# A change to a kernel

A Trainium2 kernel in Tile for eight cores. Each change is traced through the code before it is run; then its result is given, and at the end why.

## The inputs

From the reference program:

~~~python
kernel_name = 'mk_adj_preln_d2_adj_512_76e627'
~~~

The reference program's inputs, by name, type and shape, before any split over the cores:

~~~text
x: bfloat16 [4096, 512]
adj: bfloat16 [4096, 4096]
L0_gnn_W: bfloat16 [512, 512]
L1_gnn_weight: bfloat16 [512, 512]
L1_gnn_bias: bfloat16 [512]
L1_gnn_node_w: bfloat16 [512, 1]
L1_gnn_edge_w: bfloat16 [512, 512]
~~~

## The kernel

This version passes the check below.

~~~python
from concourse import bass, mybir, masks
AF = mybir.ActivationFunctionType
OP = mybir.AluOpType
AX = mybir.AxisListType
BF = mybir.dt.bfloat16
F32 = mybir.dt.float32
NB = 4
CLIP = 0.99999988079071044921875
ZMAX = 8.31776618957519531250
LNSET = "natural_log_exp_and_others"
def input_shard_spec():
    c = ("core_a", "core_b", "hbm")
    return {"x": (c, None), "adj": (c, None)}
def kernel(tc, ins, outs):
    nc = tc.nc
    x, adj, out = ins["x"], ins["adj"], outs[0]
    with (
        tc.sbuf_pool(name="st", bufs=1) as st,
        tc.sbuf_pool(name="wk", bufs=1) as wk,
        tc.sbuf_pool(name="ov", bufs=1) as ov,
        tc.psum_pool(name="ps", bufs=1) as ps,
        tc.tile_pool(name="dr", bufs=1, space=bass.MemoryType.DRAM) as dr,
    ):
        xs = st.tile([128, NB, 512], BF, name="xs")
        w0 = ov.tile([128, 4, 512], BF, name="w0", offset=20480)
        we = st.tile([128, 4, 512], BF, name="we")
        w1 = st.tile([128, 4, 512], BF, name="w1")
        nw = st.tile([128, 512], BF, name="nw")
        bi = st.tile([128, 512], BF, name="bi")
        ab = [st.tile([128, 8, NB, 128], BF, name="ab%d" % b) for b in range(NB)]
        idb = st.tile([128, 128], BF, name="idb")
        idf = st.tile([128, 128], F32, name="idf")
        onf = st.tile([128, 128], F32, name="onf")
        cst = st.tile([128, 2], F32, name="cst")
        heA = [st.tile([128, 8, 512], BF, name="heA%d" % b) for b in range(NB)]
        supA = [st.tile([128, 8, 514], BF, name="supA%d" % b) for b in range(NB)]
        x2 = [st.tile([128, 512], F32, name="x2_%d" % b) for b in range(NB)]
        heS = [st.tile([128, 512], BF, name="heS%d" % b) for b in range(NB)]
        supS = [st.tile([128, 514], BF, name="supS%d" % b) for b in range(NB)]
        at = [ov.tile([128, 32, 128], BF, name="at%d" % b, offset=b * 8192) for b in range(NB)]
        xA = [ov.tile([128, 8, 516], BF, name="xA%d" % k, offset=32768 + k * 8256) for k in range(NB)]
        oD = [dr.tile([1024, 512], BF, name="oD%d" % b) for b in range(NB)]
        nc.sync.dma_start(out=xs[:], in_=x.rearrange("(k p) d -> p k d", p=128))
        nc.sync.dma_start(out=w0[:], in_=ins["L0_gnn_W"].rearrange("(k p) d -> p k d", p=128))
        for b in range(NB):
            nc.sync.dma_start(out=ab[b][:].rearrange("p r k c -> p (r k c)"), in_=adj[b * 128:(b + 1) * 128, :])
        nc.sync.dma_start(out=we[:], in_=ins["L1_gnn_edge_w"].rearrange("(k p) d -> p k d", p=128))
        nc.sync.dma_start(out=w1[:], in_=ins["L1_gnn_weight"].rearrange("(k p) d -> p k d", p=128))
        nc.sync.dma_start(out=nw[:], in_=ins["L1_gnn_node_w"][:, :].rearrange("d o -> o d").broadcast_to([128, 512]))
        nc.sync.dma_start(out=bi[:], in_=ins["L1_gnn_bias"][:].unsqueeze(0).broadcast_to([128, 512]))
        masks.make_identity(nc, idb[:])
        masks.make_identity(nc, idf[:])
        nc.vector.memset(onf[:], 1.0)
        nc.vector.memset(cst[:, 0:1], 1e-5)
        nc.vector.memset(cst[:, 1:2], 1.0)
        eps, one = cst[:, 0:1], cst[:, 1:2]
        nc.scalar.preload_act_table_set(LNSET)
        def small(name, n=1, bufs=2):
            return wk.tile([128, n], F32, name=name, tag=name, bufs=bufs)
        def tr_ps(name):
            return ps.tile([128, 1024], BF, name=name, tag="tr", bufs=2)
        def acc_ps(name):
            return ps.tile([128, 512], F32, name=name, tag="acc", bufs=4)
        def mm_ps(name):
            return ps.tile([128, 512], F32, name=name, tag="mm", bufs=2)
        shared = [t[:] for t in (*xA, *heA, *supA, *oD)]
        with tc.collective(replica_groups=[list(range(8))], shared_outs=shared, sems=16) as cc:
            sx, sh, ss, so = (cc.sems[4 * i:4 * i + 4] for i in range(4))
            def gather(dst, src, sem, pat="R p f -> S p R f"):
                n = cc.remote_dma_broadcast_einops(dst, src, remote_sem=sem, repeat=pat)
                cc.wait_inc(sem, n, acquire=[dst])
            mv = small("mv", 2 * NB, 1)
            hh = small("hh", NB, 1)
            qq = small("qq", NB, 1)
            mxp = []
            for k in range(NB):
                s6 = small("s6", 6)
                nc.vector.bn_stats(s6[:], xs[:, k, :])
                nc.vector.bn_aggr(mv[:, 2 * k:2 * k + 2], s6[:])
                h = wk.tile([128, 512], BF, name="h", tag="h", bufs=2)
                nc.vector.tensor_scalar(h[:], xs[:, k, :], mv[:, 2 * k:2 * k + 1], 0.0, op0=OP.subtract, op1=OP.max)
                tp = tr_ps("tpx")
                for d in range(4):
                    nc.tensor.transpose(tp[:, d * 128:(d + 1) * 128], h[:, d * 128:(d + 1) * 128], idb[:])
                hT = wk.tile([128, 512], BF, name="hT", tag="hT", bufs=2)
                nc.vector.tensor_copy(hT[:], tp[:, 0:512])
                jk = wk.tile([128, 512], BF, name="jk", tag="jk", bufs=1)
                nc.vector.tensor_tensor_reduce(jk[:], h[:], h[:], 1.0, 0.0, OP.mult, OP.add, accum_out=hh[:, k:k + 1])
                mp = acc_ps("mxp")
                for d in range(4):
                    nc.tensor.matmul(mp[:], hT[:, d * 128:(d + 1) * 128], w0[:, d, :], start=d == 0, stop=d == 3)
                jk2 = wk.tile([128, 512], BF, name="jk2", tag="jk2", bufs=1)
                nc.scalar.activation(jk2[:], mp[:], AF.Square, accum_out=qq[:, k:k + 1])
                mxp.append(mp)
            vv = mv[:].rearrange("p (k t) -> p k t", t=2)[:, :, 1]
            lnv = small("lnv0", NB, 1)
            nc.scalar.activation(lnv[:], vv, AF.Ln, bias=eps)
            r2 = small("r2", NB, 1)
            nc.scalar.activation(r2[:], lnv[:], AF.Exp, scale=-1.0)
            rs = small("rs0", NB, 1)
            nc.scalar.activation(rs[:], lnv[:], AF.Exp, scale=-0.5)
            xn2 = small("xn2", NB, 1)
            nc.vector.tensor_mul(xn2[:], hh[:], r2[:])
            nc.vector.tensor_scalar_max(xn2[:], xn2[:], 1e-20)
            lx = small("lx", NB, 1)
            nc.scalar.activation(lx[:], xn2[:], AF.Ln)
            cx = small("cx", NB, 1)
            nc.scalar.activation(cx[:], lx[:], AF.Exp, scale=0.5)
            nc.vector.tensor_scalar_min(cx[:], cx[:], CLIP)
            l1 = small("l1", NB, 1)
            l2 = small("l2", NB, 1)
            nc.scalar.activation(l1[:], cx[:], AF.Ln, bias=one)
            nc.scalar.activation(l2[:], cx[:], AF.Ln, bias=one, scale=-1.0)
            ar = small("ar", NB, 1)
            nc.vector.tensor_sub(ar[:], l1[:], l2[:])
            mn2 = small("mn2", NB, 1)
            nc.vector.tensor_mul(mn2[:], qq[:], r2[:])
            nc.vector.tensor_scalar_max(mn2[:], mn2[:], 1e-20)
            lm = small("lm", NB, 1)
            nc.scalar.activation(lm[:], mn2[:], AF.Ln)
            rmn = small("rmn", NB, 1)
            nc.scalar.activation(rmn[:], lm[:], AF.Exp, scale=-0.5)
            rat = small("rat", NB, 1)
            nc.vector.tensor_sub(rat[:], lm[:], lx[:])
            nc.scalar.activation(rat[:], rat[:], AF.Exp, scale=0.5)
            yy = small("yy", NB, 1)
            nc.vector.scalar_tensor_tensor(yy[:], rat[:], 0.5, ar[:], op0=OP.mult, op1=OP.mult)
            th = small("th", NB, 1)
            nc.scalar.activation(th[:], yy[:], AF.Tanh)
            nc.vector.scalar_tensor_tensor(th[:], mn2[:], 1e-20, th[:], op0=OP.is_gt, op1=OP.mult)
            ga = small("ga", NB, 1)
            nc.vector.tensor_mul(ga[:], th[:], th[:])
            nc.vector.tensor_scalar(ga[:], ga[:], -0.5, 0.5, op0=OP.mult, op1=OP.add)
            nc.vector.reciprocal(ga[:], ga[:])
            nc.vector.tensor_scalar_max(ga[:], ga[:], 1e-15)
            gm = small("gm", NB, 1)
            nc.vector.tensor_scalar_add(gm[:], ga[:], -1.0)
            cf = small("cf", NB, 1)
            nc.vector.tensor_mul(cf[:], ga[:], th[:])
            nc.vector.tensor_mul(rmn[:], rmn[:], rs[:])
            nc.vector.tensor_mul(cf[:], cf[:], rmn[:])
            for k in range(NB):
                sx_k = ov.tile([128, 516], BF, name="xsend%d" % k, offset=24576 + k * 1056)
                nc.vector.tensor_scalar_mul(sx_k[:, 0:256], mxp[k][:, 0:256], cf[:, k:k + 1])
                nc.scalar.mul(sx_k[:, 260:516], mxp[k][:, 256:512], cf[:, k:k + 1])
                nc.vector.tensor_copy(sx_k[:, 256:257], gm[:, k:k + 1])
                nc.vector.tensor_sub(sx_k[:, 257:258], gm[:, k:k + 1], sx_k[:, 256:257])
                nc.vector.memset(sx_k[:, 258:260], 1.0)
                gather(xA[k][:], sx_k[:], sx[k])
            def trans(b):
                for k in range(NB):
                    tp = tr_ps("tpa")
                    for r in range(8):
                        nc.tensor.transpose(tp[:, r * 128:(r + 1) * 128], ab[b][:, r, k, :], idb[:])
                    dst = at[b][:, k * 8:(k + 1) * 8, :].rearrange("p r c -> p (r c)")
                    if k % 2:
                        nc.scalar.copy(dst, tp[:])
                    else:
                        nc.vector.tensor_copy(dst, tp[:])
            def aggr(bs):
                acc = {b: (acc_ps("accL"), acc_ps("accR")) for b in bs}
                for k in range(NB):
                    for b in bs:
                        for r in range(8):
                            lw = at[b][:, k * 8 + r, :]
                            s, e = k + r == 0, k * 8 + r == 31
                            nc.tensor.matmul(acc[b][0][:, 0:259], lw, xA[k][:, r, 0:259], start=s, stop=e)
                            nc.tensor.matmul(acc[b][1][:, 0:256], lw, xA[k][:, r, 260:516], start=s, stop=e)
                return acc
            nsc = [small("nsc%d" % b, 1, 1) for b in range(NB)]
            def mid(b, accs):
                aL, aR = accs
                nom = wk.tile([128, 512], F32, name="nom", tag="nom", bufs=2)
                da = small("da", 3)
                nc.vector.tensor_copy(da[:, 1:3], aL[:, 257:259])
                nc.vector.tensor_add(da[:, 0:1], aL[:, 256:257], da[:, 1:2])
                nc.vector.tensor_copy(nom[:, 0:256], aL[:, 0:256])
                nc.vector.tensor_copy(nom[:, 256:512], aR[:, 0:256])
                u = wk.tile([128, 512], F32, name="u", tag="u", bufs=1)
                n2 = small("n2")
                nc.scalar.activation(u[:], nom[:], AF.Square, accum_out=n2[:])
                pos = small("pos")
                rd = small("rd")
                t0 = small("t0")
                t1 = small("t1")
                nc.vector.tensor_scalar(pos[:], da[:, 0:1], 0.0, None, op0=OP.is_ge)
                nc.vector.tensor_scalar(pos[:], pos[:], 2.0, -1.0, op0=OP.mult, op1=OP.add)
                nc.vector.tensor_mul(t0[:], da[:, 0:1], pos[:])
                nc.vector.tensor_scalar_max(t0[:], t0[:], 1e-10)
                nc.vector.reciprocal(t0[:], t0[:])
                nc.vector.tensor_mul(rd[:], t0[:], pos[:])
                q2 = small("q2", 2)
                nc.vector.tensor_scalar(q2[:, 1:2], n2[:], rd[:], rd[:], op0=OP.mult, op1=OP.mult)
                nc.vector.tensor_scalar(q2[:, 0:1], q2[:, 1:2], -1.0, 1.0, op0=OP.mult, op1=OP.add)
                nc.vector.tensor_scalar_max(q2[:, 0:1], q2[:, 0:1], 1e-10)
                nc.vector.tensor_scalar_max(q2[:, 1:2], q2[:, 1:2], 1e-37)
                lq = small("lq", 2)
                nc.scalar.preload_act_table_set(LNSET)
                nc.scalar.activation(lq[:], q2[:], AF.Ln)
                sq = small("sq", 2)
                nc.scalar.activation(sq[:], lq[:], AF.Exp, scale=0.5)
                f = small("f")
                nc.vector.tensor_scalar_add(f[:], sq[:, 0:1], 1.0)
                nc.vector.reciprocal(f[:], f[:])
                na = small("na")
                nc.vector.tensor_scalar(na[:], f[:], sq[:, 1:2], 1e-10, op0=OP.mult, op1=OP.max)
                c = small("c")
                nc.vector.tensor_scalar_min(c[:], na[:], CLIP)
                la = small("la")
                lb = small("lb")
                nc.scalar.activation(la[:], c[:], AF.Ln, bias=one)
                nc.scalar.activation(lb[:], c[:], AF.Ln, bias=one, scale=-1.0)
                nc.vector.tensor_mul(t1[:], f[:], rd[:])
                nc.vector.reciprocal(na[:], na[:])
                nc.vector.tensor_mul(t1[:], t1[:], na[:])
                z = small("z")
                nc.vector.tensor_sub(z[:], la[:], lb[:])
                nc.vector.scalar_tensor_tensor(z[:], z[:], 0.5, da[:, 2:3], op0=OP.mult, op1=OP.mult)
                nc.vector.tensor_scalar(z[:], z[:], ZMAX, -ZMAX, op0=OP.min, op1=OP.max)
                kz = small("kz")
                nc.vector.tensor_mul(kz[:], z[:], t1[:])
                nc.scalar.activation(u[:], nom[:], AF.Relu, scale=kz[:])
                su = small("su")
                jk2 = wk.tile([128, 512], BF, name="jk2", tag="jk2", bufs=1)
                nc.scalar.activation(jk2[:], u[:], AF.Square, accum_out=su[:])
                nc.vector.tensor_scalar_max(su[:], su[:], 1e-20)
                lu = small("lu")
                nc.scalar.activation(lu[:], su[:], AF.Ln)
                un = small("un")
                nc.scalar.activation(un[:], lu[:], AF.Exp, scale=0.5)
                ru = small("ru")
                nc.scalar.activation(ru[:], lu[:], AF.Exp, scale=-0.5)
                tu = small("tu")
                nc.scalar.activation(tu[:], un[:], AF.Tanh)
                nc.scalar.preload_act_table_set(LNSET)
                nc.vector.tensor_mul(tu[:], tu[:], ru[:])
                nc.vector.scalar_tensor_tensor(x2[b][:], u[:], tu[:], xs[:, b, :], op0=OP.mult, op1=OP.add)
                s6 = small("s6", 6)
                nc.vector.bn_stats(s6[:], x2[b][:])
                m2 = small("m2", 2)
                nc.vector.bn_aggr(m2[:], s6[:])
                lv = small("lv")
                nc.scalar.activation(lv[:], m2[:, 1:2], AF.Ln, bias=eps)
                rsd = small("rsd")
                nc.scalar.activation(rsd[:], lv[:], AF.Exp, scale=-0.5)
                nmr = small("nmr")
                nc.vector.scalar_tensor_tensor(nmr[:], m2[:, 0:1], -1.0, rsd[:], op0=OP.mult, op1=OP.mult)
                h = wk.tile([128, 512], BF, name="h", tag="h", bufs=2)
                nc.scalar.activation(h[:], x2[b][:], AF.Relu, bias=nmr[:], scale=rsd[:])
                tp = tr_ps("tph")
                for d in range(4):
                    nc.tensor.transpose(tp[:, d * 128:(d + 1) * 128], h[:, d * 128:(d + 1) * 128], idb[:])
                hT = wk.tile([128, 512], BF, name="hT", tag="hT", bufs=2)
                nc.vector.tensor_copy(hT[:], tp[:, 0:512])
                hp = mm_ps("hp")
                for m in range(4):
                    for d in range(4):
                        nc.tensor.matmul(hp[:, m * 128:(m + 1) * 128], we[:, d, m * 128:(m + 1) * 128], hT[:, d * 128:(d + 1) * 128], start=d == 0, stop=d == 3)
                nc.scalar.copy(heS[b][:], hp[:])
                gather(heA[b][:], heS[b][:], sh[b])
                jk = wk.tile([128, 512], BF, name="jk", tag="jk", bufs=1)
                nc.vector.tensor_tensor_reduce(jk[:], h[:], nw[:], 1.0, 0.0, OP.mult, OP.add, accum_out=nsc[b][:])
                sp = mm_ps("sp")
                for d in range(4):
                    nc.tensor.matmul(sp[:], hT[:, d * 128:(d + 1) * 128], w1[:, d, :], start=d == 0, stop=d == 3)
                nc.vector.tensor_copy(supS[b][:, 0:512], sp[:])
                nc.vector.tensor_copy(supS[b][:, 512:513], nsc[b][:])
                nc.vector.tensor_sub(supS[b][:, 513:514], nsc[b][:], supS[b][:, 512:513])
                nc.gpsimd.tensor_tensor(x2[b][:], x2[b][:], bi[:], op=OP.add)
            trans(0)
            trans(1)
            acc = aggr([0, 1])
            mid(0, acc[0])
            mid(1, acc[1])
            trans(2)
            acc = aggr([2])
            mid(2, acc[2])
            trans(3)
            acc = aggr([3])
            mid(3, acc[3])
            for b in range(NB):
                gather(supA[b][:], supS[b][:], ss[b])
            es = [ov.tile([128, NB, 1024], F32, name="es%d" % b, offset=(b % 3) * 16384) for b in range(NB)]
            cm = [small("cm%d" % b, 8, 1) for b in range(NB)]
            def edge(b, k):
                mk = ov.tile([128, 8, 128], BF, name="mk", tag="mk", bufs=3, offset=49152)
                nc.vector.tensor_scalar(mk[:], ab[b][:, :, k, :], 0.0, -9e15, op0=OP.is_le, op1=OP.mult)
                for f in range(2):
                    ep = acc_ps("ep")
                    for m in range(4):
                        nc.tensor.matmul(ep[:], heS[b][:, m * 128:(m + 1) * 128], heA[k][:, 4 * f:4 * f + 4, m * 128:(m + 1) * 128], start=m == 0, stop=m == 3)
                    nc.vector.tensor_tensor_reduce(
                        es[b][:, k, f * 512:(f + 1) * 512], ep[:], mk[:, 4 * f:4 * f + 4, :].rearrange("p r c -> p (r c)"),
                        1.0, -3e38, OP.add, OP.max, accum_out=cm[b][:, 2 * k + f:2 * k + f + 1])
            def node():
                sa = small("sa", 32, 1)
                for k in range(NB):
                    nc.vector.tensor_add(sa[:, k * 8:(k + 1) * 8], supA[k][:, :, 512], supA[k][:, :, 513])
                m1 = small("m1", 1, 1)
                nc.vector.tensor_reduce(m1[:], sa[:], axis=AX.X, op=OP.max)
                tpm = mm_ps("tpm")
                nc.tensor.transpose(tpm[0:1, 0:128], m1[:], idf[:])
                g1 = small("g1", 1, 1)
                nc.vector.tensor_reduce(g1[0:1, :], tpm[0:1, 0:128], axis=AX.X, op=OP.max, negate=True)
                bp = mm_ps("bp")
                nc.tensor.matmul(bp[:, 0:1], onf[0:1, :], g1[0:1, :], start=True, stop=True)
                ng = small("ng", 1, 1)
                nc.vector.tensor_copy(ng[:], bp[:, 0:1])
                se = small("se", 1, 1)
                nc.scalar.activation(sa[:], sa[:], AF.Exp, bias=ng[:], accum_out=se[:])
                tb = mm_ps("tb")
                nc.tensor.matmul(tb[:, 0:1], onf[:], se[:], start=True, stop=True)
                rt = small("rt", 1, 1)
                nc.vector.reciprocal(rt[:], tb[:, 0:1])
                na = []
                for b in range(NB):
                    a = small("natt%d" % b, 1, 1)
                    nc.scalar.activation(a[:], nsc[b][:], AF.Exp, bias=ng[:])
                    nc.vector.tensor_mul(a[:], a[:], rt[:])
                    na.append(a)
                return na
            def soft(b):
                nm = small("nm")
                nc.vector.tensor_reduce(nm[:], cm[b][:], axis=AX.X, op=OP.max, negate=True)
                ds = small("ds", 4)
                pv = mm_ps("pv")
                for k in range(NB):
                    eb = ov.tile([128, 8, 128], BF, name="eb", tag="eb", bufs=2, offset=55296)
                    nc.scalar.activation(eb[:].rearrange("p r c -> p (r c)"), es[b][:, k, :], AF.Exp, bias=nm[:], accum_out=ds[:, k:k + 1])
                    nc.vector.tensor_mul(eb[:], eb[:], ab[b][:, :, k, :])
                    tp = tr_ps("tpp")
                    for r in range(8):
                        nc.tensor.transpose(tp[:, r * 128:(r + 1) * 128], eb[:, r, :], idb[:])
                    pt = ov.tile([128, 1024], BF, name="pt", tag="pt", bufs=3, offset=59392)
                    if k % 2:
                        nc.scalar.copy(pt[:], tp[:])
                    else:
                        nc.vector.tensor_copy(pt[:], tp[:])
                    for r in range(8):
                        nc.tensor.matmul(pv[:], pt[:, r * 128:(r + 1) * 128], supA[k][:, r, 0:512], start=k + r == 0, stop=k * 8 + r == 31)
                den = small("den")
                nc.vector.tensor_reduce(den[:], ds[:], axis=AX.X, op=OP.add)
                nc.vector.reciprocal(den[:], den[:])
                nc.vector.tensor_mul(den[:], den[:], natt[b][:])
                ob = wk.tile([128, 512], BF, name="ob", tag="h", bufs=2)
                nc.vector.scalar_tensor_tensor(ob[:], pv[:], den[:], x2[b][:], op0=OP.mult, op1=OP.add)
                gather(oD[b][:], ob[:], so[b], pat="R p f -> S (R p) f")
                nc.sync.dma_start(out=out.rearrange("(r k p) d -> k r p d", p=128, k=NB)[b], in_=oD[b][:].rearrange("(r p) d -> r p d", r=8))
            for b in range(3):
                for k in range(3):
                    edge(b, k)
            for b in range(3):
                edge(b, 3)
            natt = node()
            for k in range(NB):
                edge(3, k)
            for b in range(NB):
                soft(b)
~~~

## The check

Each version is built for the chip and then run in the instruction-level simulator with its race detector on. The run must end, and the outputs must be finite and agree with the reference within bounds. A version can fail by a data race, a semaphore race, a deadlock, NaN or inf, wrong values, a read of memory that it has not written, or a refusal by the build. The simulator fills memory that was never written with NaN and refuses most reads of bytes that still belong to an earlier tile. Tile gives a tile its slot at its first write; tiles of one tag take their slots in the order in which the code first writes them, while other ready work may be reordered; a deadlock over slots is found when the kernel is built. The race detector takes semaphore waits and drains, with what follows from them, as order. Queue order serves between TensorE's matmuls and transposes, except in the row-tile case below; on another engine it does not order a compute instruction's write after an earlier compute instruction's read, whatever the distance. It also counts as data races, when nothing orders them, two engines on one PSUM bank and 32-partition quadrant, reads included; two matmuls from different row tiles of one tiling mode into one bank and quadrant; and two Pool instructions in which different Q7 cores both read or both write the same 16 partitions, the cores being counted from each operand's start partition. A wait on an engine's compute instruction covers its earlier compute instructions. Most reads of SBUF or PSUM bytes last written under another tensor's name are refused, padding included.

## Change 1, to the kernel above

~~~diff
--- before.py
+++ after.py
@@ -40,7 +40,8 @@
         at = [ov.tile([128, 32, 128], BF, name="at%d" % b, offset=b * 8192) for b in range(NB)]
         xA = [ov.tile([128, 8, 516], BF, name="xA%d" % k, offset=32768 + k * 8256) for k in range(NB)]
         oD = [dr.tile([1024, 512], BF, name="oD%d" % b) for b in range(NB)]
-        nc.sync.dma_start(out=xs[:], in_=x.rearrange("(k p) d -> p k d", p=128))
+        for k in range(NB):
+            nc.sync.dma_start(out=xs[:, k, :], in_=x[k * 128:(k + 1) * 128, :])
         nc.sync.dma_start(out=w0[:], in_=ins["L0_gnn_W"].rearrange("(k p) d -> p k d", p=128))
         for b in range(NB):
             nc.sync.dma_start(out=ab[b][:].rearrange("p r k c -> p (r k c)"), in_=adj[b * 128:(b + 1) * 128, :])
@@ -64,15 +65,15 @@
         def mm_ps(name):
             return ps.tile([128, 512], F32, name=name, tag="mm", bufs=2)
         shared = [t[:] for t in (*xA, *heA, *supA, *oD)]
-        with tc.collective(replica_groups=[list(range(8))], shared_outs=shared, sems=16) as cc:
+        with tc.manual_schedule(engines={mybir.EngineType.PE}), tc.collective(replica_groups=[list(range(8))], shared_outs=shared, sems=16) as cc:
             sx, sh, ss, so = (cc.sems[4 * i:4 * i + 4] for i in range(4))
             def gather(dst, src, sem, pat="R p f -> S p R f"):
                 n = cc.remote_dma_broadcast_einops(dst, src, remote_sem=sem, repeat=pat)
                 cc.wait_inc(sem, n, acquire=[dst])
             mv = small("mv", 2 * NB, 1)
             hh = small("hh", NB, 1)
-            qq = small("qq", NB, 1)
             mxp = []
+            hs = []
             for k in range(NB):
                 s6 = small("s6", 6)
                 nc.vector.bn_stats(s6[:], xs[:, k, :])
@@ -84,69 +85,65 @@
                     nc.tensor.transpose(tp[:, d * 128:(d + 1) * 128], h[:, d * 128:(d + 1) * 128], idb[:])
                 hT = wk.tile([128, 512], BF, name="hT", tag="hT", bufs=2)
                 nc.vector.tensor_copy(hT[:], tp[:, 0:512])
-                jk = wk.tile([128, 512], BF, name="jk", tag="jk", bufs=1)
-                nc.vector.tensor_tensor_reduce(jk[:], h[:], h[:], 1.0, 0.0, OP.mult, OP.add, accum_out=hh[:, k:k + 1])
+                jk2 = wk.tile([128, 512], BF, name="jk2", tag="jk2", bufs=1)
+                nc.scalar.activation(jk2[:], h[:], AF.Square, accum_out=hh[:, k:k + 1])
                 mp = acc_ps("mxp")
                 for d in range(4):
                     nc.tensor.matmul(mp[:], hT[:, d * 128:(d + 1) * 128], w0[:, d, :], start=d == 0, stop=d == 3)
-                jk2 = wk.tile([128, 512], BF, name="jk2", tag="jk2", bufs=1)
-                nc.scalar.activation(jk2[:], mp[:], AF.Square, accum_out=qq[:, k:k + 1])
                 mxp.append(mp)
-            vv = mv[:].rearrange("p (k t) -> p k t", t=2)[:, :, 1]
-            lnv = small("lnv0", NB, 1)
-            nc.scalar.activation(lnv[:], vv, AF.Ln, bias=eps)
-            r2 = small("r2", NB, 1)
-            nc.scalar.activation(r2[:], lnv[:], AF.Exp, scale=-1.0)
-            rs = small("rs0", NB, 1)
-            nc.scalar.activation(rs[:], lnv[:], AF.Exp, scale=-0.5)
-            xn2 = small("xn2", NB, 1)
-            nc.vector.tensor_mul(xn2[:], hh[:], r2[:])
-            nc.vector.tensor_scalar_max(xn2[:], xn2[:], 1e-20)
-            lx = small("lx", NB, 1)
-            nc.scalar.activation(lx[:], xn2[:], AF.Ln)
-            cx = small("cx", NB, 1)
-            nc.scalar.activation(cx[:], lx[:], AF.Exp, scale=0.5)
-            nc.vector.tensor_scalar_min(cx[:], cx[:], CLIP)
-            l1 = small("l1", NB, 1)
-            l2 = small("l2", NB, 1)
-            nc.scalar.activation(l1[:], cx[:], AF.Ln, bias=one)
-            nc.scalar.activation(l2[:], cx[:], AF.Ln, bias=one, scale=-1.0)
-            ar = small("ar", NB, 1)
-            nc.vector.tensor_sub(ar[:], l1[:], l2[:])
-            mn2 = small("mn2", NB, 1)
-            nc.vector.tensor_mul(mn2[:], qq[:], r2[:])
-            nc.vector.tensor_scalar_max(mn2[:], mn2[:], 1e-20)
-            lm = small("lm", NB, 1)
-            nc.scalar.activation(lm[:], mn2[:], AF.Ln)
-            rmn = small("rmn", NB, 1)
-            nc.scalar.activation(rmn[:], lm[:], AF.Exp, scale=-0.5)
-            rat = small("rat", NB, 1)
-            nc.vector.tensor_sub(rat[:], lm[:], lx[:])
-            nc.scalar.activation(rat[:], rat[:], AF.Exp, scale=0.5)
-            yy = small("yy", NB, 1)
-            nc.vector.scalar_tensor_tensor(yy[:], rat[:], 0.5, ar[:], op0=OP.mult, op1=OP.mult)
-            th = small("th", NB, 1)
-            nc.scalar.activation(th[:], yy[:], AF.Tanh)
-            nc.vector.scalar_tensor_tensor(th[:], mn2[:], 1e-20, th[:], op0=OP.is_gt, op1=OP.mult)
-            ga = small("ga", NB, 1)
-            nc.vector.tensor_mul(ga[:], th[:], th[:])
-            nc.vector.tensor_scalar(ga[:], ga[:], -0.5, 0.5, op0=OP.mult, op1=OP.add)
-            nc.vector.reciprocal(ga[:], ga[:])
-            nc.vector.tensor_scalar_max(ga[:], ga[:], 1e-15)
-            gm = small("gm", NB, 1)
-            nc.vector.tensor_scalar_add(gm[:], ga[:], -1.0)
-            cf = small("cf", NB, 1)
-            nc.vector.tensor_mul(cf[:], ga[:], th[:])
-            nc.vector.tensor_mul(rmn[:], rmn[:], rs[:])
-            nc.vector.tensor_mul(cf[:], cf[:], rmn[:])
+            def piece(k):
+                lnv = small("lnv0")
+                nc.scalar.activation(lnv[:], mv[:, 2 * k + 1:2 * k + 2], AF.Ln, bias=eps)
+                r2 = small("r2")
+                nc.scalar.activation(r2[:], lnv[:], AF.Exp, scale=-1.0)
+                xn2 = small("xn2")
+                nc.vector.tensor_scalar(xn2[:], hh[:, k:k + 1], r2[:], 1e-20, op0=OP.mult, op1=OP.max)
+                lx = small("lx")
+                nc.scalar.activation(lx[:], xn2[:], AF.Ln)
+                cx = small("cx")
+                nc.scalar.activation(cx[:], lx[:], AF.Exp, scale=0.5)
+                nc.vector.tensor_scalar_min(cx[:], cx[:], CLIP)
+                l1 = small("l1")
+                l2 = small("l2")
+                nc.scalar.activation(l1[:], cx[:], AF.Ln, bias=one)
+                nc.scalar.activation(l2[:], cx[:], AF.Ln, bias=one, scale=-1.0)
+                ar = small("ar", 2)
+                nc.vector.tensor_sub(ar[:, 0:1], l1[:], l2[:])
+                nc.vector.tensor_sub(ar[:, 1:2], l2[:], l1[:])
+                hb = small("hb", 2)
+                nc.vector.tensor_scalar_mul(hb[:, 0:1], lx[:], -0.5)
+                nc.vector.tensor_scalar_mul(hb[:, 1:2], lnv[:], -0.5)
+                qq = small("qq")
+                jk = wk.tile([128, 512], BF, name="jk", tag="jk", bufs=1)
+                nc.scalar.activation(jk[:], mxp[k][:], AF.Square, accum_out=qq[:])
+                mn2 = small("mn2")
+                nc.vector.tensor_scalar(mn2[:], qq[:], r2[:], 1e-20, op0=OP.mult, op1=OP.max)
+                lm = small("lm")
+                nc.scalar.activation(lm[:], mn2[:], AF.Ln)
+                rat = small("rat")
+                nc.scalar.activation(rat[:], lm[:], AF.Exp, scale=0.5, bias=hb[:, 0:1])
+                ee = small("ee", 2)
+                nc.scalar.activation(ee[:, 0:1], rat[:], AF.Exp, scale=ar[:, 0:1])
+                nc.scalar.activation(ee[:, 1:2], rat[:], AF.Exp, scale=ar[:, 1:2])
+                rmn = small("rmn")
+                nc.scalar.activation(rmn[:], lm[:], AF.Exp, scale=-0.5, bias=hb[:, 1:2])
+                cf = small("cf")
+                nc.vector.tensor_scalar(cf[:], ee[:, 0:1], ee[:, 1:2], rmn[:], op0=OP.subtract, op1=OP.mult)
+                nz = small("nz")
+                nc.vector.tensor_scalar(nz[:], mn2[:], 1e-20, 0.5, op0=OP.is_gt, op1=OP.mult)
+                nc.vector.tensor_mul(cf[:], cf[:], nz[:])
+                sk = ov.tile([128, 516], BF, name="xsend%d" % k, offset=24576 + k * 1056)
+                nc.vector.tensor_scalar_mul(sk[:, 0:256], mxp[k][:, 0:256], cf[:])
+                nc.scalar.mul(sk[:, 260:516], mxp[k][:, 256:512], cf[:])
+                gm = small("gm")
+                nc.vector.tensor_add(gm[:], ee[:, 0:1], ee[:, 1:2])
+                nc.vector.tensor_scalar(gm[:], gm[:], 0.5, 1e-15 - 1.0, op0=OP.mult, op1=OP.max)
+                nc.vector.tensor_copy(sk[:, 256:257], gm[:])
+                nc.vector.tensor_sub(sk[:, 257:258], gm[:], sk[:, 256:257])
+                nc.vector.memset(sk[:, 258:260], 1.0)
+                gather(xA[k][:], sk[:], sx[k])
             for k in range(NB):
-                sx_k = ov.tile([128, 516], BF, name="xsend%d" % k, offset=24576 + k * 1056)
-                nc.vector.tensor_scalar_mul(sx_k[:, 0:256], mxp[k][:, 0:256], cf[:, k:k + 1])
-                nc.scalar.mul(sx_k[:, 260:516], mxp[k][:, 256:512], cf[:, k:k + 1])
-                nc.vector.tensor_copy(sx_k[:, 256:257], gm[:, k:k + 1])
-                nc.vector.tensor_sub(sx_k[:, 257:258], gm[:, k:k + 1], sx_k[:, 256:257])
-                nc.vector.memset(sx_k[:, 258:260], 1.0)
-                gather(xA[k][:], sx_k[:], sx[k])
+                piece(k)
             def trans(b):
                 for k in range(NB):
                     tp = tr_ps("tpa")
@@ -157,19 +154,20 @@
                         nc.scalar.copy(dst, tp[:])
                     else:
                         nc.vector.tensor_copy(dst, tp[:])
-            def aggr(bs):
-                acc = {b: (acc_ps("accL"), acc_ps("accR")) for b in bs}
-                for k in range(NB):
-                    for b in bs:
-                        for r in range(8):
-                            lw = at[b][:, k * 8 + r, :]
-                            s, e = k + r == 0, k * 8 + r == 31
-                            nc.tensor.matmul(acc[b][0][:, 0:259], lw, xA[k][:, r, 0:259], start=s, stop=e)
-                            nc.tensor.matmul(acc[b][1][:, 0:256], lw, xA[k][:, r, 260:516], start=s, stop=e)
-                return acc
+            accs = {}
+            def aggr(b, k):
+                if k == 0:
+                    accs[b] = (acc_ps("accL"), acc_ps("accR"))
+                aL, aR = accs[b]
+                for r in range(8):
+                    lw = at[b][:, k * 8 + r, :]
+                    s, e = k + r == 0, k * 8 + r == 31
+                    nc.tensor.matmul(aL[:, 0:259], lw, xA[k][:, r, 0:259], start=s, stop=e)
+                    nc.tensor.matmul(aR[:, 0:256], lw, xA[k][:, r, 260:516], start=s, stop=e)
             nsc = [small("nsc%d" % b, 1, 1) for b in range(NB)]
-            def mid(b, accs):
-                aL, aR = accs
+            hts = {}
+            def mida(b):
+                aL, aR = accs[b]
                 nom = wk.tile([128, 512], F32, name="nom", tag="nom", bufs=2)
                 da = small("da", 3)
                 nc.vector.tensor_copy(da[:, 1:3], aL[:, 257:259])
@@ -183,19 +181,20 @@
                 rd = small("rd")
                 t0 = small("t0")
                 t1 = small("t1")
-                nc.vector.tensor_scalar(pos[:], da[:, 0:1], 0.0, None, op0=OP.is_ge)
-                nc.vector.tensor_scalar(pos[:], pos[:], 2.0, -1.0, op0=OP.mult, op1=OP.add)
-                nc.vector.tensor_mul(t0[:], da[:, 0:1], pos[:])
-                nc.vector.tensor_scalar_max(t0[:], t0[:], 1e-10)
+                nc.vector.tensor_scalar(pos[:], da[:, 0:1], 0.0, 2.0, op0=OP.is_ge, op1=OP.mult)
+                nc.vector.tensor_scalar_add(pos[:], pos[:], -1.0)
+                nc.vector.tensor_scalar(t0[:], da[:, 0:1], pos[:], 1e-10, op0=OP.mult, op1=OP.max)
                 nc.vector.reciprocal(t0[:], t0[:])
                 nc.vector.tensor_mul(rd[:], t0[:], pos[:])
+                ha = small("ha")
+                nc.vector.tensor_scalar_mul(ha[:], da[:, 2:3], 0.5)
                 q2 = small("q2", 2)
-                nc.vector.tensor_scalar(q2[:, 1:2], n2[:], rd[:], rd[:], op0=OP.mult, op1=OP.mult)
-                nc.vector.tensor_scalar(q2[:, 0:1], q2[:, 1:2], -1.0, 1.0, op0=OP.mult, op1=OP.add)
+                sqr = small("sqr")
+                nc.vector.tensor_scalar(sqr[:], n2[:], rd[:], rd[:], op0=OP.mult, op1=OP.mult)
+                nc.vector.tensor_scalar(q2[:, 0:1], sqr[:], -1.0, 1.0, op0=OP.mult, op1=OP.add)
                 nc.vector.tensor_scalar_max(q2[:, 0:1], q2[:, 0:1], 1e-10)
-                nc.vector.tensor_scalar_max(q2[:, 1:2], q2[:, 1:2], 1e-37)
+                nc.vector.tensor_scalar_max(q2[:, 1:2], sqr[:], 1e-37)
                 lq = small("lq", 2)
-                nc.scalar.preload_act_table_set(LNSET)
                 nc.scalar.activation(lq[:], q2[:], AF.Ln)
                 sq = small("sq", 2)
                 nc.scalar.activation(sq[:], lq[:], AF.Exp, scale=0.5)
@@ -210,12 +209,10 @@
                 lb = small("lb")
                 nc.scalar.activation(la[:], c[:], AF.Ln, bias=one)
                 nc.scalar.activation(lb[:], c[:], AF.Ln, bias=one, scale=-1.0)
-                nc.vector.tensor_mul(t1[:], f[:], rd[:])
                 nc.vector.reciprocal(na[:], na[:])
-                nc.vector.tensor_mul(t1[:], t1[:], na[:])
+                nc.vector.tensor_scalar(t1[:], f[:], rd[:], na[:], op0=OP.mult, op1=OP.mult)
                 z = small("z")
-                nc.vector.tensor_sub(z[:], la[:], lb[:])
-                nc.vector.scalar_tensor_tensor(z[:], z[:], 0.5, da[:, 2:3], op0=OP.mult, op1=OP.mult)
+                nc.vector.tensor_scalar(z[:], la[:], lb[:], ha[:], op0=OP.subtract, op1=OP.mult)
                 nc.vector.tensor_scalar(z[:], z[:], ZMAX, -ZMAX, op0=OP.min, op1=OP.max)
                 kz = small("kz")
                 nc.vector.tensor_mul(kz[:], z[:], t1[:])
@@ -228,12 +225,17 @@
                 nc.scalar.activation(lu[:], su[:], AF.Ln)
                 un = small("un")
                 nc.scalar.activation(un[:], lu[:], AF.Exp, scale=0.5)
+                ev = small("ev")
+                nc.scalar.activation(ev[:], un[:], AF.Exp, scale=-2.0)
                 ru = small("ru")
                 nc.scalar.activation(ru[:], lu[:], AF.Exp, scale=-0.5)
+                ep = small("epl")
+                nc.vector.tensor_scalar_add(ep[:], ev[:], 1.0)
+                nc.vector.reciprocal(ep[:], ep[:])
+                em = small("emi")
+                nc.vector.tensor_scalar(em[:], ev[:], -1.0, 1.0, op0=OP.mult, op1=OP.add)
                 tu = small("tu")
-                nc.scalar.activation(tu[:], un[:], AF.Tanh)
-                nc.scalar.preload_act_table_set(LNSET)
-                nc.vector.tensor_mul(tu[:], tu[:], ru[:])
+                nc.vector.tensor_scalar(tu[:], em[:], ep[:], ru[:], op0=OP.mult, op1=OP.mult)
                 nc.vector.scalar_tensor_tensor(x2[b][:], u[:], tu[:], xs[:, b, :], op0=OP.mult, op1=OP.add)
                 s6 = small("s6", 6)
                 nc.vector.bn_stats(s6[:], x2[b][:])
@@ -247,11 +249,16 @@
                 nc.vector.scalar_tensor_tensor(nmr[:], m2[:, 0:1], -1.0, rsd[:], op0=OP.mult, op1=OP.mult)
                 h = wk.tile([128, 512], BF, name="h", tag="h", bufs=2)
                 nc.scalar.activation(h[:], x2[b][:], AF.Relu, bias=nmr[:], scale=rsd[:])
-                tp = tr_ps("tph")
+                nc.gpsimd.tensor_tensor(x2[b][:], x2[b][:], bi[:], op=OP.add)
+                hs.append(h)
+            def midb(b):
+                h = hs[b]
+                tp = ps.tile([128, 1024], BF, name="tph", tag="mm", bufs=2)
                 for d in range(4):
                     nc.tensor.transpose(tp[:, d * 128:(d + 1) * 128], h[:, d * 128:(d + 1) * 128], idb[:])
                 hT = wk.tile([128, 512], BF, name="hT", tag="hT", bufs=2)
                 nc.vector.tensor_copy(hT[:], tp[:, 0:512])
+                hts[b] = hT
                 hp = mm_ps("hp")
                 for m in range(4):
                     for d in range(4):
@@ -260,26 +267,17 @@
                 gather(heA[b][:], heS[b][:], sh[b])
                 jk = wk.tile([128, 512], BF, name="jk", tag="jk", bufs=1)
                 nc.vector.tensor_tensor_reduce(jk[:], h[:], nw[:], 1.0, 0.0, OP.mult, OP.add, accum_out=nsc[b][:])
+            def midc(b):
+                hT = hts[b]
                 sp = mm_ps("sp")
                 for d in range(4):
                     nc.tensor.matmul(sp[:], hT[:, d * 128:(d + 1) * 128], w1[:, d, :], start=d == 0, stop=d == 3)
                 nc.vector.tensor_copy(supS[b][:, 0:512], sp[:])
                 nc.vector.tensor_copy(supS[b][:, 512:513], nsc[b][:])
                 nc.vector.tensor_sub(supS[b][:, 513:514], nsc[b][:], supS[b][:, 512:513])
-                nc.gpsimd.tensor_tensor(x2[b][:], x2[b][:], bi[:], op=OP.add)
-            trans(0)
-            trans(1)
-            acc = aggr([0, 1])
-            mid(0, acc[0])
-            mid(1, acc[1])
-            trans(2)
-            acc = aggr([2])
-            mid(2, acc[2])
-            trans(3)
-            acc = aggr([3])
-            mid(3, acc[3])
-            for b in range(NB):
-                gather(supA[b][:], supS[b][:], ss[b])
+                if b == NB - 1:
+                    for i in range(NB):
+                        gather(supA[i][:], supS[i][:], ss[i])
             es = [ov.tile([128, NB, 1024], F32, name="es%d" % b, offset=(b % 3) * 16384) for b in range(NB)]
             cm = [small("cm%d" % b, 8, 1) for b in range(NB)]
             def edge(b, k):
@@ -319,40 +317,89 @@
                     nc.vector.tensor_mul(a[:], a[:], rt[:])
                     na.append(a)
                 return na
-            def soft(b):
-                nm = small("nm")
-                nc.vector.tensor_reduce(nm[:], cm[b][:], axis=AX.X, op=OP.max, negate=True)
-                ds = small("ds", 4)
-                pv = mm_ps("pv")
-                for k in range(NB):
-                    eb = ov.tile([128, 8, 128], BF, name="eb", tag="eb", bufs=2, offset=55296)
-                    nc.scalar.activation(eb[:].rearrange("p r c -> p (r c)"), es[b][:, k, :], AF.Exp, bias=nm[:], accum_out=ds[:, k:k + 1])
-                    nc.vector.tensor_mul(eb[:], eb[:], ab[b][:, :, k, :])
-                    tp = tr_ps("tpp")
-                    for r in range(8):
-                        nc.tensor.transpose(tp[:, r * 128:(r + 1) * 128], eb[:, r, :], idb[:])
-                    pt = ov.tile([128, 1024], BF, name="pt", tag="pt", bufs=3, offset=59392)
-                    if k % 2:
-                        nc.scalar.copy(pt[:], tp[:])
-                    else:
-                        nc.vector.tensor_copy(pt[:], tp[:])
-                    for r in range(8):
-                        nc.tensor.matmul(pv[:], pt[:, r * 128:(r + 1) * 128], supA[k][:, r, 0:512], start=k + r == 0, stop=k * 8 + r == 31)
+            pvs = {}
+            dss = {}
+            nms = {}
+            pts = {}
+            def softa(b, k):
+                if k == 0:
+                    nms[b] = small("nm")
+                    nc.vector.tensor_reduce(nms[b][:], cm[b][:], axis=AX.X, op=OP.max, negate=True)
+                    dss[b] = small("ds", 4)
+                eb = ov.tile([128, 8, 128], BF, name="eb", tag="eb", bufs=2, offset=55296)
+                nc.scalar.activation(eb[:].rearrange("p r c -> p (r c)"), es[b][:, k, :], AF.Exp, bias=nms[b][:], accum_out=dss[b][:, k:k + 1])
+                nc.vector.tensor_mul(eb[:], eb[:], ab[b][:, :, k, :])
+                tp = tr_ps("tpp")
+                for r in range(8):
+                    nc.tensor.transpose(tp[:, r * 128:(r + 1) * 128], eb[:, r, :], idb[:])
+                pt = ov.tile([128, 1024], BF, name="pt", tag="pt", bufs=3, offset=59392)
+                if k % 2:
+                    nc.scalar.copy(pt[:], tp[:])
+                else:
+                    nc.vector.tensor_copy(pt[:], tp[:])
+                pts[b, k] = pt
+            def softb(b, k):
+                if k == 0:
+                    pvs[b] = mm_ps("pv")
+                pv, pt = pvs[b], pts[b, k]
+                for r in range(8):
+                    nc.tensor.matmul(pv[:], pt[:, r * 128:(r + 1) * 128], supA[k][:, r, 0:512], start=k + r == 0, stop=k * 8 + r == 31)
+                if k < NB - 1:
+                    return
                 den = small("den")
-                nc.vector.tensor_reduce(den[:], ds[:], axis=AX.X, op=OP.add)
+                nc.vector.tensor_reduce(den[:], dss[b][:], axis=AX.X, op=OP.add)
                 nc.vector.reciprocal(den[:], den[:])
                 nc.vector.tensor_mul(den[:], den[:], natt[b][:])
                 ob = wk.tile([128, 512], BF, name="ob", tag="h", bufs=2)
                 nc.vector.scalar_tensor_tensor(ob[:], pv[:], den[:], x2[b][:], op0=OP.mult, op1=OP.add)
-                gather(oD[b][:], ob[:], so[b], pat="R p f -> S (R p) f")
-                nc.sync.dma_start(out=out.rearrange("(r k p) d -> k r p d", p=128, k=NB)[b], in_=oD[b][:].rearrange("(r p) d -> r p d", r=8))
+                obs.append(ob)
+            steps = [(b, k) for b in range(NB) for k in range(NB)]
+            obs = []
+            trans(0)
+            trans(1)
+            aggr(0, 0)
+            aggr(1, 0)
+            trans(2)
+            aggr(0, 1)
+            aggr(1, 1)
+            trans(3)
+            for k in (2, 3):
+                aggr(0, k)
+                aggr(1, k)
+            mida(0)
+            for k in range(NB):
+                aggr(2, k)
+            mida(1)
+            aggr(3, 0)
+            midb(0)
+            mida(2)
+            for k in range(1, NB):
+                aggr(3, k)
+            midb(1)
+            mida(3)
+            midc(0)
+            midc(1)
+            edge(0, 0)
+            edge(1, 0)
+            midb(2)
+            midc(2)
+            edge(2, 0)
             for b in range(3):
-                for k in range(3):
+                edge(b, 1)
+            midb(3)
+            midc(3)
+            for k in (2, 3):
+                for b in range(3):
                     edge(b, k)
-            for b in range(3):
-                edge(b, 3)
             natt = node()
             for k in range(NB):
                 edge(3, k)
-            for b in range(NB):
-                soft(b)
+            softa(0, 0)
+            for n in range(16):
+                if n < 15:
+                    softa(*steps[n + 1])
+                softb(*steps[n])
+                if n % 4 == 3:
+                    b = n // 4
+                    gather(oD[b][:], obs[b][:], so[b], pat="R p f -> S (R p) f")
+                    nc.sync.dma_start(out=out.rearrange("(r k p) d -> k r p d", p=128, k=NB)[b], in_=oD[b][:].rearrange("(r p) d -> r p d", r=8))
~~~

### Trace

1. Hunks in order.
 - `xs` load: one DMA becomes four, each filling `xs[:, k, :]` `[128,512]`.
 - `tc.manual_schedule(engines={mybir.EngineType.PE})` wraps the collective, so the PE stream follows the order in which the code is written.
 - `qq` becomes a per-block small; `hs` is added; `hh` comes from an ACT Square into `jk2`.
 - The head chain becomes `piece(k)`, with smalls of 2 bufs, `xsend%d`, `xA[k]` and `sx[k]`.
 - `aggr(bs)` becomes `aggr(b, k)` on tag `acc` (4 slots).
 - `mid` splits into `mida`, `midb`, `midc`; `tph` moves from tag `tr` to `mm`; Tanh becomes Exp algebra; the Pool add on `x2` moves earlier.
 - `soft` splits into `softa` (eb, tr, pt) and `softb` (pv, ob).
 - The driver order is rewritten. The offsets of `es` and the counts of `mk`, `eb`, `pt` stay.

2. `xs` load: `x[k*128:(k+1)*128, :]` is row k*128+p, the same element as `"(k p) d -> p k d"`. The four pieces cover all 512 columns of all four blocks, so no byte of `xs` stays unwritten.

3. Head arithmetic. The old `cf` was ga·th·rmn with ga = 1/(0.5−0.5·th²) = 2cosh²(y), so ga·th = sinh(2y), and 2y = rat·ar. The new `ee` columns are exp(±rat·ar); their difference times `rmn` times `nz` (0.5 or 0) gives the same product. `gm` was 2cosh²(y)−1 = cosh(2y), now 0.5 times the sum. `rat` = exp(0.5·lm − 0.5·lx) matches, and `rmn` takes −0.5·lnv as its bias, which replaces `rs`. Every new pointer scalar is a `[P,1]` F32 tile in SBUF. Each of `nz`, `hb`, `ee` is written in the piece before it is read. Values agree.

4. `mida` arithmetic. tanh(un) = (1−e^(−2un))/(1+e^(−2un)) is `em`·`ep`; multiplied by `ru`, as before. `z` = (la−lb)·(0.5·da2) and `t1` = f·rd·na are the old products regrouped. `sqr` replaces reuse of `q2[:,1:2]`. The moved Pool add follows in code the last read of the unbiased `x2` (`h` Relu), and Tile tracks that read-then-write across engines. No difference of value.

5. PSUM space: `tr` 2 × 2 KiB, `acc` 4, `mm` 2: eight banks, full and unchanged. `tph` of 1024 bf16 is 2048 bytes, the size of an `mm` slot.

6. Does the fixed PE order jam on `acc` early? `mxp` 0–3 fill the four slots. `aggr(0,0)` needs two of them; `piece(0)` and `piece(1)` need no further PE work. `aggr(1,0)` takes the other two after pieces 2 and 3. `aggr(2,0)` needs accL/accR of 0, whose readers are the copies at the top of `mida(0)`, free of PE. `aggr(3,0)` needs those of 1, freed by `mida(1)`. No cycle.

7. `trans(3)` in PE order: `at3` (24576–32768) overlies `xsend0..3` (24576 up to 28776). Its copies wait for the sends, which hang on pieces 0–3, whose matmuls are behind on PE. `at2` (16384–24576) overlies `w0` (20480–24576), last read by the `mxp` matmuls. Both are satisfied without later PE work.

8. Tags `h` and `hT`, 2 slots each. `mida(2)` needs h0 free: `midb(0)` precedes it and reads it last. `mida(3)` needs h1: `midb(1)` precedes. hT2 in `midb(2)` needs `midc(0)`, already written; hT3 needs `midc(1)`, likewise. `mm` runs tph, hp, tph, hp, sp, sp and so on, each evacuated by DVE or ACT with no later PE work.

9. Edges of blocks 0–2: `es0` covers 0–16384 over `at0`, `at1`; `es1` 16384–32768 over `at2`, `at3`; `es2` 32768–49152 over `xA0` and `xA1`. `mk` (49152–55296) lies over `xA1` and `xA2`. All are last read by aggr(3), which is ahead in PE order. These proceed, and `node()` follows with only `mm` banks.

10. Block 3: `offset=(b % 3) * 16384` places `es3` at 0–16384, the bytes of `es0`. In code, `for k in range(NB): edge(3, k)` comes before `softa(0, 0)`, while `es0` is last read by the exps of `softa(0, 0..3)`. So the first write of `es3`, the DVE `tensor_tensor_reduce` of `edge(3,0)`, needs `es0` to be released, and a release depends on all accessors of the tile: all four exps of block 0.

11. Can those exps run while PE keeps its written order? PE does `edge(3,0)`: ep 1 and 2; `edge(3,1)`: ep 3 and 4. All four `acc` slots are held, since each ep is read only by the reduce that writes `es3`. `edge(3,2)` asks for a fifth ep and stops. On ACT, exp (0,0) and (0,1) take the two `eb` slots. Exp (0,2) needs an `eb` back, and the last reader of `eb` is `nc.tensor.transpose(..., eb[:, r, :], idb[:])`, which stands on PE behind `edge(3,2)` and `edge(3,3)`.

12. The circle: PE `edge(3,2)` → ep slot → DVE reduce of `edge(3,0)` → `es0` released → exp (0,3) → `eb` slot → PE transposes of `softa(0,0)` → behind `edge(3,2)`. Before the change PE was free to take the ready transposes of soft(0) ahead of the blocked matmuls, so the same code order worked.

13. Would byte-wise ordering break it? If `es3[:, 0, :]` waited only for exp (0,0), then `edge(3,0)` and `edge(3,1)` would drain, freeing four ep slots for `edge(3,2)` and `edge(3,3)`, and PE would reach the transposes. But the slot is handed over per tile, at the first write, after release of the earlier tile; the byte-wise escape does not apply. The body of `manual_schedule` is not printed; its reading as program order on PE rests on the name and on the hand interleaving of the driver.

14. Rest: `softb` uses `pts[b, k]` from the `softa` one step earlier; `pt` has 3 slots and `pv` 2, in order. `obs[b]` is appended before `gather`. Semaphores keep one use each (`sx`, `sh`, `ss`, `so`).

15. Forecast: arithmetic and the earlier slots hold; the one fault is the cycle over `es0`/`es3`, the four `acc` slots and the two `eb` slots under a fixed PE order. It does not depend on timing, so the build should find a deadlock.

Verdict before the run: it deadlocks (chance of passing: 14 in 100).

### Result

The version deadlocked.

~~~text
concourse.bass_interp.DeadlockException: Deadlock detected!
Tile eb_1683 (needed by I-1684, InstActivation from kernel.py::330) is waiting for a slot of tag 'eb' (without tag= or offset=, a tile's tag is its name) of pool 'ov' (bufs=2); all of that tag's slots are held by eb_1646, eb_1660.
Tile mk_1629 (needed by I-1630, InstTensorScalarPtr from kernel.py::285) is waiting for a slot of tag 'mk' (without tag= or offset=, a tile's tag is its name) of pool 'ov' (bufs=3); all of that tag's slots are held by mk_1587, mk_1601, mk_1615.
Tile nm_1828 (needed by I-1829, InstTensorReduce from kernel.py::327) is waiting for a slot of tag 'nm' (without tag= or offset=, a tile's tag is its name) of pool 'wk' (bufs=2); all of that tag's slots are held by nm_1643, nm_1727.
Tile es3_473 (needed by I-1594, InstCustomDveAnt from kernel.py::290) is waiting for a slot of tag 'offset=0 bytes=16384 bufs=1 align_bytes=32' of pool 'ov' (bufs=1); all of that tag's slots are held by es0_470.
Tile ep_1617 (needed by I-1618, InstMatmult from kernel.py::289) is waiting for a slot of tag 'acc' of pool 'ps' (bufs=4); all of that tag's slots are held by ep_1589, ep_1595, ep_1603, ep_1609.
If the tiles on a line above must be live at the same time, raise bufs= for their tag or give some of them another tag.
If tiles on the same bytes must be live at the same time, give one of them other bytes, for example with offset= or a larger ring window.
Core 0, ins I-1619, InstMatmult from kernel.py::289 deadlocked waiting for instruction I-1618, InstMatmult from kernel.py::289 to start in instruction I-1619
Core 0, ins I-1620, InstMatmult from kernel.py::289 deadlocked waiting for instruction I-1619, InstMatmult from kernel.py::289 to start in instruction I-1620
Core 0, ins I-1622, InstCustomDveAnt from kernel.py::290 deadlocked waiting for instruction I-1621, InstMatmult from kernel.py::289 to complete in instruction I-1622
[cut]
~~~

## Trying a fix

Steps 10 to 12 found this circle: `es3_473` waits for `es0_470`, `ep_1617` of `edge(3, 2)` for the four `ep` tiles, `eb_1683` of `softa(0, 2)` for `eb_1646` and `eb_1660`. Block 3's edges must stand behind `softa(0, 3)` on PE. The message's tail is cut.

~~~diff
--- before.py
+++ after.py
@@ -393,6 +393,4 @@
                     edge(b, k)
             natt = node()
-            for k in range(NB):
-                edge(3, k)
             softa(0, 0)
             for n in range(16):
@@ -400,4 +398,7 @@
                     softa(*steps[n + 1])
                 softb(*steps[n])
+                if n == 2:
+                    for k in range(NB):
+                        edge(3, k)
                 if n % 4 == 3:
                     b = n // 4
~~~

At `n == 2` all four exps of block 0 are written, and their transposes precede `edge(3, 0)` on PE, so `es0` can be released. The fourth `pt` reuses the slot that `softb(0, 0)` frees; `eb`, `tr` and `mm` drain without block 3. `es3` is complete before `softa(3, 0)` at `n == 11`. The remaining risk is in the rewritten arithmetic or a race, since the build had stopped before the simulator could judge either. Chance of passing: 86 in 100.

The patched version passed the check.

The run confirms that moving the loop cures the deadlock, and that the rewritten arithmetic and the handoffs pass; it was not run on a chip. It gives up block 3's edges ahead of the first `softa` and `softb` calls. "must stand behind `softa(0, 3)` on PE" is too strong: `edge(3, 2)` need only follow the transposes of `softa(0, 0)` and `softa(0, 1)`, whose `eb` slots serve the last two Exps of block 0.

## Why change 1 failed

The deciding rule is that tiles placed by offset on the same bytes keep the first writes in program order, and that the new tile waits for the last use of the old one. `es0` is one tile of four blocks, so its last use is the Exp of `softa(0, 3)`. Before the change the same overlay stood, but nothing pinned TensorE, so block 0's transposes could be taken first.

On a chip. The build stops while the instructions are being ordered, so no program exists and nothing reaches a chip.

The trace in hindsight. Steps 10 to 12 decided it. Step 13 rightly shuts the per-block escape, since `es0` is one tile, and the patched version leaves it one.

The byte ranges of step 9 hold: `xA1` ends at 32768 + 2 × 8256 = 49280 and `xA2` runs 49280 to 57536, so `es2` lies over `xA0` and `xA1`, and `mk` over the end of `xA1` and part of `xA2`.

Step 9 is false in "All are last read by aggr(3)": that holds for `at3` and the `xA` tiles, while `at0`, `at1` and `at2` are last read by `aggr(0, 3)`, `aggr(1, 3)` and `aggr(2, 3)`. Those calls also stand ahead of the edges in TensorE's order, so the step's conclusion stands.

Step 13 guessed that `manual_schedule` fixes TensorE's order, its body not being printed. Both runs fit that: the ring closed with the edges of block 3 written first, and the patched version, which mends it by code order alone, passed. Steps 7 and 8, on `at3` and on the `h`, `hT` and `mm` slots, agree with that pass.

To carry over. When a change pins one engine to code order, list each tile that reuses another's bytes and check that every last reader of the old tile can finish without an instruction that the pinned engine holds behind the new tile's work, counting the slots of each tag in between.
